# A change to a kernel

A Trainium2 kernel in Tile. Each change is traced through the code before it is run; then its result is given, and at the end why.

## The inputs

From the reference program:

~~~python
kernel_name = 'mk_hybrid_d1_jaxref_r4_6a0e86'
~~~

The reference program's inputs, by name, type and shape:

~~~text
L0_attn_a_x: float32 [4, 1024, 256]
L0_attn_a_w_qkv: float32 [768, 256]
L0_attn_a_w_gated: float32 [256, 256]
L0_attn_a_w_proj: float32 [256, 256]
L0_attn_a_gn_weight: float32 [256]
L0_attn_a_gn_bias: float32 [256]
L0_attn_b_time_maa_x: float32 [256]
L0_attn_b_time_maa_wkvrg: float32 [5, 256]
L0_attn_b_tm_w1: float32 [256, 160]
L0_attn_b_tm_w2: float32 [5, 32, 256]
L0_attn_b_time_decay: float32 [256]
L0_attn_b_td_w1: float32 [256, 64]
L0_attn_b_td_w2: float32 [64, 256]
L0_attn_b_time_faaaa: float32 [16, 16]
L0_attn_b_Wr: float32 [256, 256]
L0_attn_b_Wk: float32 [256, 256]
L0_attn_b_Wv: float32 [256, 256]
L0_attn_b_Wg: float32 [256, 256]
L0_attn_b_Wo: float32 [256, 256]
L0_attn_b_ln_w: float32 [256]
L0_attn_b_ln_b: float32 [256]
L0_ffn_Wg: float32 [8, 256]
L0_ffn_bg: float32 [8]
L0_ffn_w1: float32 [8, 512, 256]
L0_ffn_w2: float32 [8, 256, 256]
~~~

## The kernel

This version passes the check below. Parts that the changes do not touch are left out, as marked.

~~~python
from contextlib import ExitStack
import numpy as np
import concourse.bass as bass
import concourse.tile as tile
from concourse import mybir
from concourse.ap import dram_disjoint_views
from concourse._compat import with_exitstack
F32 = mybir.dt.float32
I32 = mybir.dt.int32
AF = mybir.ActivationFunctionType
ALU = mybir.AluOpType
AX = mybir.AxisListType
P = 128
B, T, C = 4, 1024, 256
KC = C // P
BLK = 512
NB = T // BLK
NT = BLK // P
H, D = 16, 16
GH = P // D
E = 8
DFF = 512
EPS = 1e-5
NEG = -3.0e38
GRP = 4
O_ID, O_CAUSAL, O_AVG, O_ONES, O_GAMMA = 0, 128, 256, 384, 512
O_HEAD = 768
O_PAR = O_HEAD + GH
O_KEY = O_PAR + 2
O_TRI = O_KEY + E
O_ALL = O_TRI + P
O_STEP = O_ALL + P
NTT = B * T // P
O_CHAIN = O_STEP + NTT
O_NUM = O_CHAIN + NTT * E
NSL = 2 * NTT + E - 1
N_CONST = O_NUM + NSL
V_GNW, V_GNB, V_MAAX, V_MAA, V_DECAY, V_U, V_LNW, V_LNB = 0, 1, 2, 3, 8, 9, 10, 11
N_VEC = 12
@with_exitstack
def hybrid_kernel(
    ctx: ExitStack,
    tc: tile.TileContext,
    x: bass.AP,
    rope: bass.AP,
    consts: bass.AP,
    vecs: bass.AP,
    w_qkv: bass.AP,
# ... lines 49 to 59 left out
    router: bass.AP,
    router_b: bass.AP,
    w1: bass.AP,
    w2: bass.AP,
    out: bass.AP,
):
    nc = tc.nc
    mm = nc.tensor.matmul
    keep = ctx.enter_context(tc.tile_pool(name="keep", bufs=1))
    small = ctx.enter_context(tc.tile_pool(name="small", bufs=4))
    ps = ctx.enter_context(tc.tile_pool(name="ps", bufs=4, space=bass.MemoryType.PSUM))
    ps2 = ctx.enter_context(tc.tile_pool(name="ps2", bufs=2, space=bass.MemoryType.PSUM))
    ps3 = ctx.enter_context(tc.tile_pool(name="ps3", bufs=2, space=bass.MemoryType.PSUM))
    def bank(pool, shape, name, tag):
        t = pool.tile([P, 512], F32, name=name, tag=tag)
        n = int(np.prod(shape[1:]))
        if len(shape) == 2:
            return t[:, :n]
        return t[:, :n].rearrange("p (a b) -> p a b", b=shape[2])
    def psum(shape, name):
        return bank(ps, shape, name, "mm")
    cst = keep.tile([P, N_CONST], F32, name="cst")
    nc.sync.dma_start(out=cst, in_=consts)
    res = {}
    def load_x(b):
        for k in range(NB):
            r = keep.tile([P, NT, C], F32, name=f"res{b}_{k}", tag=f"res{b}_{k}")
            nc.sync.dma_start(
                out=r, in_=x[b, k * BLK : (k + 1) * BLK, :].rearrange("(i p) c -> p i c", p=P)
            )
            res[b, k] = r
    load_x(0)
    vec = keep.tile([P, KC, N_VEC], F32, name="vec")
    nc.sync.dma_start(out=vec, in_=vecs.rearrange("p (k n) -> p k n", k=KC))
    ident = cst[:, O_ID : O_ID + P]
    causal = cst[:, O_CAUSAL : O_CAUSAL + P]
    avg = cst[:, O_AVG : O_AVG + P]
    ones = cst[:, O_ONES : O_ONES + P]
    gamma = cst[:, O_GAMMA : O_GAMMA + 2 * P].rearrange("p (g c) -> p g c", g=KC)
    heads = cst[:, O_HEAD : O_HEAD + GH]
# ... lines 100 to 102 left out
    before = cst[:, O_TRI : O_TRI + P]
# ... lines 104 to 107 left out
    mhalf = keep.tile([P, 64], F32, name="mhalf")
    nc.gpsimd.memset(mhalf, -0.5)
    def weight(src, name, pool=keep):
        n = src.shape[1]
        t = pool.tile([P, KC, n], F32, name=name)
        nc.sync.dma_start(out=t, in_=src.rearrange("(k p) n -> p k n", p=P))
        return t
    def inv_sqrt(o, var, n, name, scale=1.0):
        t = small.tile([P, n], F32, name=name, tag=f"var{n}", bufs=2)
        nc.gpsimd.tensor_scalar(t, var, scale, EPS, ALU.mult, ALU.add)
        nc.gpsimd.tensor_tensor(o, t, mhalf[:, :n], ALU.pow)
    def norm_t(r, xT, off, work, who, bufs=2):
        xns = []
        mv = small.tile([P, NT, 2], F32, name=f"{who}mv", tag="mv")
        for i in range(NT):
            st = small.tile([P, 6], F32, name=f"{who}st", tag="st")
            nc.vector.bn_stats(st, r[:, i, :])
            nc.vector.bn_aggr(mv[:, i, :], st)
        rstd = small.tile([P, NT], F32, name=f"{who}rstd", tag="rstd")
        inv_sqrt(rstd, mv[:, :, 1], NT, f"{who}ve")
        tp = [psum([P, BLK], f"{who}tp{k}") for k in range(KC)]
        for i in range(NT):
            xn = work.tile([P, C], F32, name=f"{who}xn", tag=f"{who}xn", bufs=bufs)
            xns.append(xn)
            nc.vector.tensor_scalar(
                xn, r[:, i, :], mv[:, i, 0:1], rstd[:, i : i + 1], ALU.subtract, ALU.mult
            )
            for k in range(KC):
                nc.tensor.transpose(
                    tp[k][:, i * P : (i + 1) * P], xn[:, k * P : (k + 1) * P], ident
                )
        for k in range(KC):
            nc.scalar.copy(xT[:, k, off : off + BLK], tp[k])
        return xns
    def retention(b, pa, wqkv, wgate, wproj, tab):
        xT, gT = [], []
        for k in range(NB):
            t = pa.tile([P, KC, BLK], F32, name="a_xT", tag="a_xT", bufs=3)
            norm_t(res[b, k], t, 0, pa, "a_")
            xT.append(t)
            g = pa.tile([P, KC, BLK], F32, name="a_gT", tag="a_gT", bufs=2)
# ... lines 149 to 155 left out
        yT = pa.tile([P, KC, T], F32, name="a_yT", tag="a_yT", bufs=1)
        stats = small.tile([P, KC, NB, 6], F32, name="a_stats", tag="a_stats", bufs=2)
        state = None
        for ch in range(T // P):
# ... lines 160 to 169 left out
            v = pa.tile([P, C], F32, name="a_v", tag="a_v", bufs=2)
            nc.scalar.copy(v, vp)
            t1 = pa.tile([P, 2 * C], F32, name="a_t1", tag="a_t1", bufs=2)
            t2 = pa.tile([P, 2 * C], F32, name="a_t2", tag="a_t2", bufs=2)
            qk = pa.tile([P, 2 * C], F32, name="a_qk", tag="a_qk", bufs=2)
# ... lines 175 to 181 left out
            qT = pa.tile([P, KC, P], F32, name="a_qT", tag="a_qT", bufs=2)
            kE = pa.tile([P, KC, P], F32, name="a_kE", tag="a_kE", bufs=2)
            kO = pa.tile([P, KC, P], F32, name="a_kO", tag="a_kO", bufs=2)
# ... lines 185 to 188 left out
            for j in range(4):
# ... lines 190 to 195 left out
                pt = pa.tile([P, 4, P], F32, name="a_pt", tag="a_pt", bufs=5)
# ... lines 197 to 212 left out
            if ch < T // P - 1:
# ... lines 214 to 217 left out
                new = pa.tile([P, KC, P], F32, name="a_state", tag="a_state", bufs=2)
                if state is None:
                    nc.vector.tensor_mul(new, kv, gamma)
                else:
                    ssum = pa.tile([P, KC, P], F32, name="a_ssum", tag="a_ssum", bufs=2)
# ... lines 223 to 225 left out
            y = pa.tile([P, C], F32, name="a_y", tag="a_y", bufs=2)
# ... lines 227 to 231 left out
        mv = small.tile([P, KC, 2], F32, name="a_gmv", tag="a_gmv", bufs=2)
# ... lines 233 to 236 left out
        mp = psum([P, KC], "a_mp")
        mm(mp, lhsT=avg, rhs=mv[:, :, 0], start=True, stop=True)
        mean = small.tile([P, KC], F32, name="a_mean", tag="a_mean", bufs=2)
        nc.vector.tensor_copy(mean, mp)
        dev = small.tile([P, KC], F32, name="a_dev", tag="a_dev", bufs=2)
        nc.vector.tensor_sub(dev, mv[:, :, 0], mean)
        nc.vector.tensor_mul(dev, dev, dev)
        spread = small.tile([P, KC], F32, name="a_spread", tag="a_spread", bufs=2)
        nc.vector.tensor_add(spread, dev, mv[:, :, 1])
        vp = psum([P, KC], "a_varp")
        mm(vp, lhsT=avg, rhs=spread, start=True, stop=True)
        var = small.tile([P, KC], F32, name="a_var", tag="a_var", bufs=2)
        nc.vector.tensor_copy(var, vp)
        rstd = small.tile([P, KC], F32, name="a_rs", tag="a_rs", bufs=2)
        inv_sqrt(rstd, var, KC, "a_gve")
        scale = small.tile([P, KC], F32, name="a_scale", tag="a_scale", bufs=2)
        nc.vector.tensor_mul(scale, rstd, vec[:, :, V_GNW])
        for k in range(NB):
            oT = pa.tile([P, KC, BLK], F32, name="a_oT", tag="a_xT", bufs=3)
            for g in range(KC):
                yn = pa.tile([P, BLK], F32, name="a_yn", tag="a_t1", bufs=2)
# ... lines 258 to 265 left out
            project(oT, wproj, res[b, k], "a_")
    def project(zT, w, r, who):
        for i in range(0, NT, 2):
            op = psum([P, 2, C], f"{who}op")
            for n in range(2):
                for c in range(KC):
                    mm(op[:, n, :], lhsT=zT[:, c, (i + n) * P : (i + n + 1) * P], rhs=w[:, c, :],
                       start=(c == 0), stop=(c == KC - 1))
            nc.vector.tensor_add(r[:, i : i + 2, :], op, r[:, i : i + 2, :])
    def moe(pm, last):
        def sm(shape, name, dt=F32):
            return pm.tile(shape, dt, name=name, tag=name, bufs=1)
        xns = []
        logit = sm([P, NTT, E], "m_logit")
        for bk in range(B * NB):
            r = res[bk // NB, bk % NB]
            tT = pm.tile([P, KC, BLK], F32, name="m_tT", tag="m_tT", bufs=2)
            xns += norm_t(r, tT, 0, pm, "m_", 4 * NB * B)
            lp = psum([P, NT, E], "m_lp")
            for i in range(NT):
                for c in range(KC):
                    mm(lp[:, i, :], lhsT=tT[:, c, i * P : (i + 1) * P], rhs=wr[:, c, :],
                       start=(c == 0), stop=(c == KC - 1))
            nc.vector.tensor_add(
                logit[:, bk * NT : (bk + 1) * NT, :], lp,
                bias.unsqueeze(1).to_broadcast([P, NT, E]),
            )
        def wide(t):
            return t.unsqueeze(2).to_broadcast([P, NTT, E])
        tops, hots = [], []
# ... lines 296 to 311 left out
        both = sm([P, NTT, E], "m_both")
        nc.vector.tensor_add(both, hots[0], hots[1])
        rp = psum([P, NTT * E], "m_rank")
        mm(rp, lhsT=before, rhs=both.rearrange("p i e -> p (i e)"), start=True, stop=True)
        np_ = psum([P, NTT * E], "m_count")
        mm(np_, lhsT=every, rhs=both.rearrange("p i e -> p (i e)"), start=True, stop=True)
# ... lines 318 to 324 left out
        more = sm([P, E, NTT], "m_more")
# ... lines 326 to 328 left out
        tiles = sm([P, E], "m_tiles")
# ... lines 330 to 338 left out
        of = sm([P, NSL], "m_of")
# ... lines 340 to 351 left out
        at = []
# ... lines 353 to 375 left out
        p2 = sm([P, NTT], "m_p2")
# ... lines 377 to 379 left out
        def fetch(j):
            if j % GRP == 0:
                n = min(GRP, NSL - j)
                t = pm.tile([P, GRP, C], F32, name="m_xg", tag="m_xg", bufs=2)
# ... lines 384 to 393 left out
            xt[j] = pm.tile([P, KC, P], F32, name="m_xt", tag="m_xt", bufs=2)
            nc.scalar.copy(xt[j], tp)
        def up(j):
            hp = psum([P, DFF], "m_hp")
            for c in range(KC):
                mm(hp, lhsT=xt[j][:, c, :],
                   rhs=w1a[:, bass.ds(ev[j], 1), c, :].rearrange("p o n -> p (o n)"),
                   start=(c == 0), stop=(c == KC - 1))
            sg = pm.tile([P, C], F32, name="m_sg", tag="m_sg", bufs=2)
            nc.scalar.activation(sg, hp[:, 0:C], AF.Silu)
            act[j] = pm.tile([P, C], F32, name="m_a", tag="m_a", bufs=2)
            nc.vector.tensor_mul(act[j], hp[:, C : 2 * C], sg)
        def turn(j):
            tp = bank(ps3, [P, KC, P], "m_atp", "p3")
            for c in range(KC):
                nc.tensor.transpose(tp[:, c, :], act[j][:, c * P : (c + 1) * P], ident)
            aT[j] = pm.tile([P, KC, P], F32, name="m_aT", tag="m_aT", bufs=2)
            nc.vector.tensor_copy(aT[j], tp)
        def down(j):
# ... lines 413 to 417 left out
            if j % GRP == 0:
                yg[j // GRP] = pm.tile([P, GRP, C], F32, name="m_yg", tag="m_yg", bufs=2)
            t = yg[j // GRP]
            nc.scalar.copy(t[:, j % GRP, :], op)
            if j % GRP == GRP - 1 or j == NSL - 1:
# ... lines 423 to 426 left out
                )
        def expert(j):
            ev[j] = nc.tensor.value_load(ofi[0:1, j : j + 1], min_val=0, max_val=E - 1)
        with tc.manual_schedule(engines={mybir.EngineType.PE}):
# ... lines 431 to 443 left out
        for i in range(NTT):
            b, k = divmod(i // NT, NB)
            for n in range(2):
                y = pm.tile([P, C], F32, name="m_y", tag="m_y", bufs=6)
# ... lines 448 to 452 left out
                nc.vector.scalar_tensor_tensor(
                    r, y, share[n][:, i : i + 1], r, ALU.mult, ALU.add
                )
            if last and i % NT == NT - 1:
                store(b, k)
    def store(b, k):
        nc.sync.dma_start(
            out=out[b, k * BLK : (k + 1) * BLK, :].rearrange("(i p) c -> p i c", p=P),
            in_=res[b, k],
        )
    def rwkv(b, pw, w):
        carry = pw.tile([P, KC, D], F32, name="w_carry", tag="w_carry", bufs=2)
        prev = None
        for k in range(NB):
            r = res[b, k]
            xT = pw.tile([P, KC, BLK + 1], F32, name="w_xT", tag="w_xT", bufs=2)
            if k == 0:
                nc.gpsimd.memset(xT[:, :, 0:1], 0.0)
            else:
                nc.gpsimd.tensor_copy(xT[:, :, 0:1], prev[:, :, BLK : BLK + 1])
            prev = xT
            norm_t(r, xT, 1, pw, "w_")
            now = xT[:, :, 1 : BLK + 1]
            sx = pw.tile([P, KC, BLK], F32, name="w_sx", tag="w_sx", bufs=1)
            nc.vector.tensor_sub(sx, xT[:, :, 0:BLK], now)
            def half(name):
                return pw.tile([P, BLK], F32, name=name, tag="w_t", bufs=3)
            def full(name, bufs=1, n=BLK):
                return pw.tile([P, KC, n], F32, name=name, tag=name, bufs=bufs)
            def mixed():
                return pw.tile([P, KC, BLK], F32, name="w_xf", tag="w_xf", bufs=2)
            xx = mixed()
            for c in range(KC):
                nc.vector.scalar_tensor_tensor(
                    xx[:, c, :], sx[:, c, :], vec[:, c, V_MAAX : V_MAAX + 1], now[:, c, :],
                    ALU.mult, ALU.add,
                )
            m0 = pw.tile([P, BLK], F32, name="w_m0", tag="w_m0", bufs=1)
            m1 = pw.tile([32, BLK], F32, name="w_m1", tag="w_m1", bufs=1)
            for dst, lo, n in ((m0, 0, P), (m1, P, 32)):
                mp = psum([P, BLK], "w_mp")
                for c in range(KC):
                    mm(mp[:n, :], lhsT=w["tm_w1"][:, c, lo : lo + n], rhs=xx[:, c, :],
                       start=(c == 0), stop=(c == KC - 1))
                nc.scalar.activation(dst, mp[:n, :], AF.Tanh)
            def mix(f):
                xf = mixed()
                rows = slice(32 * f, 32 * f + 32) if f < 4 else slice(0, 32)
                a, m = (w["tm_w2a"], m0) if f < 4 else (w["tm_w2b"], m1)
                for c in range(KC):
                    dp = psum([P, BLK], "w_dp")
                    mm(dp, lhsT=a[rows, c * P : (c + 1) * P], rhs=m[rows, :], start=True, stop=True)
                    t = half("w_dm")
                    nc.vector.scalar_tensor_tensor(
                        t, dp, vec[:, c, V_MAA + f : V_MAA + f + 1], sx[:, c, :], ALU.add, ALU.mult
                    )
                    nc.gpsimd.tensor_add(xf[:, c, :], t, now[:, c, :])
                return xf
            def projected(xf, wt, n, emit):
                for m in range(n):
                    pp = psum([P, BLK], "w_pp")
                    for c in range(KC):
                        mm(pp, lhsT=wt[:, c, m * P : (m + 1) * P], rhs=xf[:, c, :],
                           start=(c == 0), stop=(c == KC - 1))
                    emit(m, pp)
            xf = mix(0)
            tp = psum([P, BLK], "w_twp")
            for c in range(KC):
                mm(tp[:64, :], lhsT=w["td_w1"][:, c, :], rhs=xf[:, c, :],
                   start=(c == 0), stop=(c == KC - 1))
            tw = half("w_tw")
            nc.scalar.activation(tw[:64, :], tp[:64, :], AF.Tanh)
            wT = full("w_wT", n=BLK + 1)
            nc.gpsimd.memset(wT[:, :, 0:1], 1.0)
            for m in range(KC):
                wp = psum([P, BLK], "w_wp")
                mm(wp, lhsT=w["td_w2"][:, m * P : (m + 1) * P], rhs=tw[:64, :],
                   start=True, stop=True)
                ew = half("w_ew")
                nc.scalar.activation(ew, wp, AF.Exp, bias=vec[:, m, V_DECAY : V_DECAY + 1])
                nc.scalar.activation(wT[:, m, 1 : BLK + 1], ew, AF.Exp, scale=-1.0)
            kT, vT, rT, gT = full("w_kT"), full("w_vT"), full("w_rT"), full("w_gT")
            projected(mix(1), w["k"], KC, lambda m, p: nc.scalar.copy(kT[:, m, :], p))
            projected(mix(2), w["v"], KC, lambda m, p: nc.scalar.copy(vT[:, m, :], p))
            projected(mix(3), w["r"], KC, lambda m, p: nc.scalar.copy(rT[:, m, :], p))
            projected(mix(4), w["g"], KC,
                      lambda m, p: nc.scalar.activation(gT[:, m, :], p, AF.Silu))
            y = pw.tile([P, NT, C], F32, name="w_y", tag="w_y", bufs=1)
            for g in range(KC):
                ruk = half("w_ruk")
                nc.vector.scalar_tensor_tensor(
                    ruk, kT[:, g, :], vec[:, g, V_U : V_U + 1], rT[:, g, :], ALU.mult, ALU.mult
                )
                cp = psum([P, BLK], "w_cp")
                mm(cp, lhsT=ones, rhs=ruk, start=True, stop=True)
                bonus = half("w_bonus")
                nc.vector.tensor_mul(bonus, cp, vT[:, g, :])
                yp = bank(ps3, [P, NT, P], "w_yp", "p3")
                for i in range(NT):
                    mm(yp[:, i, :], lhsT=bonus[:, i * P : (i + 1) * P], rhs=ident,
                       start=(i == 0), stop=False)
                for n in range(D):
                    vb = bank(ps2, [P, BLK], "w_vb", "p2")
                    mm(vb, lhsT=w["pick"][:, n, :], rhs=vT[:, g, :], start=True, stop=True)
                    a = w["a"][n % len(w["a"])]
                    nc.vector.tensor_mul(a[:, 1 : BLK + 1], vb, kT[:, g, :])
                    s = pw.tile([P, BLK + 1], F32, name="w_s", tag="w_s", bufs=2)
                    nc.vector.tensor_tensor_scan(
                        s, wT[:, g, :], a, 0.0 if k == 0 else carry[:, g, n : n + 1],
                        ALU.mult, ALU.add,
                    )
                    if k < NB - 1:
                        nc.gpsimd.tensor_copy(carry[:, g, n : n + 1], s[:, BLK : BLK + 1])
                    rs = pw.tile([P, BLK], F32, name="w_rs", tag="w_rs", bufs=2)
                    nc.vector.tensor_mul(rs, s[:, 0:BLK], rT[:, g, :])
                    for i in range(NT):
                        mm(yp[:, i, n::D], lhsT=rs[:, i * P : (i + 1) * P], rhs=heads,
                           start=False, stop=(n == D - 1 and i == NT - 1))
                nc.scalar.copy(y[:, :, g * P : (g + 1) * P], yp)
            NH = NT * H
            y3 = y.rearrange("p i (h v) -> p (i h) v", v=D)
            tot = small.tile([P, NH], F32, name="w_tot", tag="w_tot", bufs=2)
            nc.vector.tensor_reduce(tot, y3, AX.X, ALU.add)
            yc = pw.tile([P, NT, C], F32, name="w_yc", tag="w_yc", bufs=1)
            c3 = yc.rearrange("p i (h v) -> p (i h) v", v=D)
            nc.vector.scalar_tensor_tensor(
                c3, tot.unsqueeze(2).to_broadcast([P, NH, D]), -1.0 / D, y3, ALU.mult, ALU.add
            )
            nc.scalar.activation(y, yc, AF.Square)
            sq = small.tile([P, NH], F32, name="w_sq", tag="w_sq", bufs=2)
            nc.vector.tensor_reduce(sq, y3, AX.X, ALU.add)
            rstd = small.tile([P, NH], F32, name="w_rstd", tag="w_rstd", bufs=2)
            inv_sqrt(rstd, sq, NH, "w_ve2", 1.0 / D)
            nc.vector.tensor_mul(c3, c3, rstd.unsqueeze(2).to_broadcast([P, NH, D]))
            zT = mixed()
            for g in range(KC):
                tp = psum([P, BLK], "w_tpy")
                for i in range(NT):
                    nc.tensor.transpose(
                        tp[:, i * P : (i + 1) * P], yc[:, i, g * P : (g + 1) * P], ident
                    )
                t = half("w_yl")
                nc.scalar.activation(
                    t, tp, AF.Identity, scale=vec[:, g, V_LNW : V_LNW + 1],
                    bias=vec[:, g, V_LNB : V_LNB + 1],
                )
                nc.vector.tensor_mul(zT[:, g, :], t, gT[:, g, :])
            project(zT, w["o"], r, "w_")
    xg_all = tc.dram_tile([NSL * P, C], F32, name="xg_all")
    yg_all = tc.dram_tile([NSL * P, C], F32, name="yg_all")
    xg_views = dram_disjoint_views(xg_all, 2 * NTT)
    wr = weight(router, "wr")
    bias = keep.tile([P, E], F32, name="bias")
    nc.sync.dma_start(out=bias, in_=router_b.partition_broadcast(P))
    w1a = keep.tile([P, E, KC, DFF], F32, name="w1a")
    w2a = keep.tile([P, E, KC, C], F32, name="w2a")
    with tc.tile_pool(name="pa", bufs=1) as pa:
        wqkv = weight(w_qkv, "wqkv", pa)
        wgate = weight(w_gated, "wgate", pa)
        tab = pa.tile([P, T // P, 2, 2 * C], F32, name="tab")
        for h in range(4):
# ... lines 614 to 616 left out
            )
        wproj = weight(w_proj, "wproj", pa)
        for b in range(1, B):
            load_x(b)
        for e in range(E):
            nc.sync.dma_start(out=w1a[:, e, :, :], in_=w1[e].rearrange("(k p) n -> p k n", p=P))
            nc.sync.dma_start(out=w2a[:, e, :, :], in_=w2[e].rearrange("(k p) n -> p k n", p=P))
        zero = pa.tile([P, GRP, C], F32, name="zero")
        nc.gpsimd.memset(zero, 0.0)
        for j0 in range(0, NSL, GRP):
            n = min(GRP, NSL - j0)
            nc.sync.dma_start(
                out=xg_all[j0 * P : (j0 + n) * P, :].rearrange("(j p) c -> p j c", p=P),
                in_=zero[:, 0:n, :],
            )
        for b in range(B):
            retention(b, pa, wqkv, wgate, wproj, tab)
    with tc.tile_pool(name="pm1", bufs=1) as pm:
        moe(pm, False)
    with tc.tile_pool(name="pw", bufs=1) as pw:
        w = {n: weight(s, f"w_{n}", pw) for n, s in
             (("tm_w1", tm_w1), ("td_w1", td_w1), ("k", w_k), ("v", w_v), ("r", w_r), ("g", w_g),
              ("o", w_o))}
        w["tm_w2a"] = pw.tile([P, C], F32, name="tm_w2a")
        nc.sync.dma_start(out=w["tm_w2a"], in_=tm_w2[0:P, :])
        w["tm_w2b"] = pw.tile([32, C], F32, name="tm_w2b")
        nc.sync.dma_start(out=w["tm_w2b"], in_=tm_w2[P : P + 32, :])
        w["td_w2"] = pw.tile([64, C], F32, name="td_w2")
        nc.sync.dma_start(out=w["td_w2"], in_=td_w2)
        w["pick"] = pw.tile([P, D, P], F32, name="pick")
        for n in range(D):
            nc.gpsimd.tensor_copy(
                w["pick"][:, n, :].rearrange("p (h k) -> p h k", k=D),
                ident.rearrange("p (h v) -> p h v", v=D)[:, :, n : n + 1]
                .to_broadcast([P, GH, D]),
            )
        w["a"] = []
        for n in range(2):
            a = pw.tile([P, BLK + 1], F32, name=f"w_a{n}")
            nc.gpsimd.memset(a[:, 0:1], 0.0)
            w["a"].append(a)
        for b in range(B):
            rwkv(b, pw, w)
    with tc.tile_pool(name="pm2", bufs=1) as pm:
        moe(pm, True)
def rope_tables():
    f = np.float32
    half = np.arange(0, D, 2, dtype=f)
    inv = (f(1.0) / f(10000.0) ** (half / f(D))).astype(f)
    t = np.arange(T, dtype=f)
    freq = np.repeat(t[:, None] * inv[None, :], 2, axis=-1).astype(f)
    sv = ((half + f(0.4 * D)) / f(1.4 * D)).astype(f)
    scale = np.repeat(sv[None, :] ** ((t - T // 2) / f(512.0))[:, None], 2, axis=-1)
    freq, scale = freq.astype(np.float64), scale.astype(np.float64)
    gamma = (f(1.0) - f(2.0) ** (f(-5.0) - np.arange(H, dtype=f))).astype(np.float64)
    pos = np.arange(T) % P
    up = gamma[None, :] ** pos[:, None]
    sign = np.where(np.arange(D) % 2 == 0, -1.0, 1.0)
    out = np.empty((T, 2, 2, H, D), np.float64)
    for j, (s, g) in enumerate(((scale * D**-0.5, up), (1.0 / scale, 1.0 / up))):
        out[:, 0, j] = (np.cos(freq) * s)[:, None, :] * g[:, :, None]
        out[:, 1, j] = (np.sin(freq) * s * sign)[:, None, :] * g[:, :, None]
    out = out.reshape(T // P, P, 2 * 2 * C).transpose(1, 0, 2)
    return np.ascontiguousarray(out.reshape(P, -1).astype(f))
def constants():
    c = np.zeros((P, N_CONST), np.float32)
    i = np.arange(P)
    block = i[:, None] // D == i[None, :] // D
# ... lines 685 to 693 left out
    c[:, O_PAR + 1] = (i // D) % 2 == 1
    c[:, O_KEY : O_KEY + E] = np.arange(E, 0, -1)
    c[:, O_TRI : O_TRI + P] = i[:, None] < i[None, :]
    c[:, O_ALL : O_ALL + P] = 1.0
    c[:, O_STEP : O_STEP + NTT] = P * np.arange(NTT)
    c[:, O_CHAIN : O_CHAIN + NTT * E] = np.arange(NTT * E) % NTT > 0
    c[:, O_NUM : O_NUM + NSL] = np.arange(NSL)
    return c
def kernel(**inputs):
    import concourse.bacc as bacc
    from concourse.bass_utils import run_bass_kernel_spmd
    g = {k: np.asarray(v) for k, v in inputs.items()}
    a, b, f = "L0_attn_a_", "L0_attn_b_", "L0_ffn_"
    rows = [g[a + "gn_weight"], g[a + "gn_bias"], g[b + "time_maa_x"], *g[b + "time_maa_wkvrg"],
            g[b + "time_decay"], g[b + "time_faaaa"].reshape(C), g[b + "ln_w"], g[b + "ln_b"]]
    vecs = np.stack(rows).reshape(N_VEC, KC, P).transpose(2, 1, 0).reshape(P, KC * N_VEC)
    given = {
        "x": g[a + "x"],
        "rope": rope_tables(),
        "consts": constants(),
        "vecs": vecs,
        "w_qkv": g[a + "w_qkv"].T,
        "w_gated": g[a + "w_gated"].T,
        "w_proj": g[a + "w_proj"].T,
        "tm_w1": g[b + "tm_w1"],
        "tm_w2": g[b + "tm_w2"].reshape(5 * 32, C),
        "td_w1": g[b + "td_w1"],
        "td_w2": g[b + "td_w2"],
        "w_r": g[b + "Wr"],
        "w_k": g[b + "Wk"],
        "w_v": g[b + "Wv"],
        "w_g": g[b + "Wg"],
        "w_o": g[b + "Wo"],
        "router": g[f + "Wg"].T,
        "router_b": g[f + "bg"],
        "w1": g[f + "w1"].transpose(0, 2, 1),
        "w2": g[f + "w2"].transpose(0, 2, 1),
    }
    nc = bacc.Bacc("TRN2", target_bir_lowering=False, num_devices=1)
    arrays, args = {}, {}
    for name, v in given.items():
        v = np.ascontiguousarray(v)
        arrays[f"in_{name}"] = v
        args[name] = nc.dram_tensor(
            f"in_{name}", v.shape, mybir.dt.from_np(v.dtype), kind="ExternalInput"
        ).ap()
    args["out"] = nc.dram_tensor("out_0", (B, T, C), F32, kind="ExternalOutput").ap()
    with tile.TileContext(nc) as tc:
        hybrid_kernel(tc, **args)
    r = run_bass_kernel_spmd(nc, [arrays], core_ids=[0])
    return r.results[0]["out_0"]
~~~

## The check

Each version is built for the chip and then run in the instruction-level simulator with its race detector on. The run must end, and the outputs must be finite and agree with the reference within bounds. A version can fail by a data race, a semaphore race, a deadlock, NaN or inf, wrong values, a read of memory that it has not written, or a refusal by the build. The simulator fills memory that was never written with NaN and refuses most reads of bytes that still belong to an earlier tile. Tile gives a tile its slot at its first write; tiles of one tag take their slots in the order in which the code first writes them, while other ready work may be reordered; a deadlock over slots is found when the kernel is built.

## Change 1, to the kernel above

~~~diff
--- before.py
+++ after.py
@@ -34,7 +34,15 @@
 O_CHAIN = O_STEP + NTT
 O_NUM = O_CHAIN + NTT * E
 NSL = 2 * NTT + E - 1
-N_CONST = O_NUM + NSL
+N_KEEP = O_NUM + NSL
+O_PICK = 0
+O_SEL = O_PICK + 4 * P
+O_SUM = O_SEL + 4 * 32
+O_CEN = O_SUM + P
+O_VAR = O_CEN + P
+O_REP = O_VAR + KC * 32
+N_MORE = O_REP + KC * P
+N_CONST = N_KEEP + N_MORE
 V_GNW, V_GNB, V_MAAX, V_MAA, V_DECAY, V_U, V_LNW, V_LNB = 0, 1, 2, 3, 8, 9, 10, 11
 N_VEC = 12
 @with_exitstack
@@ -67,9 +75,8 @@
     mm = nc.tensor.matmul
     keep = ctx.enter_context(tc.tile_pool(name="keep", bufs=1))
     small = ctx.enter_context(tc.tile_pool(name="small", bufs=4))
-    ps = ctx.enter_context(tc.tile_pool(name="ps", bufs=4, space=bass.MemoryType.PSUM))
-    ps2 = ctx.enter_context(tc.tile_pool(name="ps2", bufs=2, space=bass.MemoryType.PSUM))
-    ps3 = ctx.enter_context(tc.tile_pool(name="ps3", bufs=2, space=bass.MemoryType.PSUM))
+    def banks(name, bufs):
+        return tc.tile_pool(name=name, bufs=bufs, space=bass.MemoryType.PSUM)
     def bank(pool, shape, name, tag):
         t = pool.tile([P, 512], F32, name=name, tag=tag)
         n = int(np.prod(shape[1:]))
@@ -78,8 +85,8 @@
         return t[:, :n].rearrange("p (a b) -> p a b", b=shape[2])
     def psum(shape, name):
         return bank(ps, shape, name, "mm")
-    cst = keep.tile([P, N_CONST], F32, name="cst")
-    nc.sync.dma_start(out=cst, in_=consts)
+    cst = keep.tile([P, N_KEEP], F32, name="cst")
+    nc.sync.dma_start(out=cst, in_=consts[:, 0:N_KEEP])
     res = {}
     def load_x(b):
         for k in range(NB):
@@ -275,6 +282,11 @@
     def moe(pm, last):
         def sm(shape, name, dt=F32):
             return pm.tile(shape, dt, name=name, tag=name, bufs=1)
+        w1a = pm.tile([P, E, KC, DFF], F32, name="w1a")
+        w2a = pm.tile([P, E, KC, C], F32, name="w2a")
+        for e in range(E):
+            nc.sync.dma_start(out=w1a[:, e, :, :], in_=w1[e].rearrange("(k p) n -> p k n", p=P))
+            nc.sync.dma_start(out=w2a[:, e, :, :], in_=w2[e].rearrange("(k p) n -> p k n", p=P))
         xns = []
         logit = sm([P, NTT, E], "m_logit")
         for bk in range(B * NB):
@@ -460,153 +472,187 @@
             out=out[b, k * BLK : (k + 1) * BLK, :].rearrange("(i p) c -> p i c", p=P),
             in_=res[b, k],
         )
-    def rwkv(b, pw, w):
-        carry = pw.tile([P, KC, D], F32, name="w_carry", tag="w_carry", bufs=2)
-        prev = None
-        for k in range(NB):
-            r = res[b, k]
-            xT = pw.tile([P, KC, BLK + 1], F32, name="w_xT", tag="w_xT", bufs=2)
-            if k == 0:
-                nc.gpsimd.memset(xT[:, :, 0:1], 0.0)
-            else:
-                nc.gpsimd.tensor_copy(xT[:, :, 0:1], prev[:, :, BLK : BLK + 1])
-            prev = xT
-            norm_t(r, xT, 1, pw, "w_")
-            now = xT[:, :, 1 : BLK + 1]
-            sx = pw.tile([P, KC, BLK], F32, name="w_sx", tag="w_sx", bufs=1)
-            nc.vector.tensor_sub(sx, xT[:, :, 0:BLK], now)
-            def half(name):
-                return pw.tile([P, BLK], F32, name=name, tag="w_t", bufs=3)
-            def full(name, bufs=1, n=BLK):
-                return pw.tile([P, KC, n], F32, name=name, tag=name, bufs=bufs)
-            def mixed():
-                return pw.tile([P, KC, BLK], F32, name="w_xf", tag="w_xf", bufs=2)
-            xx = mixed()
+    def rwkv(b, k, pw, w, vbank, ybank, link):
+        r = res[b, k]
+        xT = pw.tile([P, KC, BLK + 1], F32, name="w_xT", tag="w_xT", bufs=2)
+        if k == 0:
+            nc.gpsimd.memset(xT[:, :, 0:1], 0.0)
+        else:
+            nc.gpsimd.tensor_copy(xT[:, :, 0:1], link["x"][:, :, BLK : BLK + 1])
+        link["x"] = xT
+        norm_t(r, xT, 1, pw, "w_")
+        now = xT[:, :, 1 : BLK + 1]
+        sx = pw.tile([P, KC, BLK], F32, name="w_sx", tag="w_sx", bufs=1)
+        nc.gpsimd.tensor_sub(sx, xT[:, :, 0:BLK], now)
+        def half(name):
+            return pw.tile([P, BLK], F32, name=name, tag="w_t", bufs=4)
+        def full(name, bufs=2, n=BLK):
+            return pw.tile([P, KC, n], F32, name=name, tag=name, bufs=bufs)
+        def mixed():
+            return pw.tile([P, KC, BLK], F32, name="w_xf", tag="w_xf", bufs=2)
+        xx = mixed()
+        for c in range(KC):
+            nc.vector.scalar_tensor_tensor(
+                xx[:, c, :], sx[:, c, :], vec[:, c, V_MAAX : V_MAAX + 1], now[:, c, :],
+                ALU.mult, ALU.add,
+            )
+        m0 = pw.tile([P, BLK], F32, name="w_m0", tag="w_m0", bufs=1)
+        m1 = pw.tile([32, BLK], F32, name="w_m1", tag="w_m1", bufs=1)
+        for dst, lo, n in ((m0, 0, P), (m1, P, 32)):
+            mp = psum([P, BLK], "w_mp")
             for c in range(KC):
+                mm(mp[:n, :], lhsT=w["tm_w1"][:, c, lo : lo + n], rhs=xx[:, c, :],
+                   start=(c == 0), stop=(c == KC - 1))
+            nc.scalar.activation(dst, mp[:n, :], AF.Tanh)
+        def mix(f):
+            xf = mixed()
+            rows = slice(32 * f, 32 * f + 32) if f < 4 else slice(0, 32)
+            a, m = (w["tm_w2a"], m0) if f < 4 else (w["tm_w2b"], m1)
+            for c in range(KC):
+                dp = psum([P, BLK], "w_dp")
+                mm(dp, lhsT=a[rows, c * P : (c + 1) * P], rhs=m[rows, :], start=True, stop=True)
+                t = half("w_dm")
                 nc.vector.scalar_tensor_tensor(
-                    xx[:, c, :], sx[:, c, :], vec[:, c, V_MAAX : V_MAAX + 1], now[:, c, :],
-                    ALU.mult, ALU.add,
-                )
-            m0 = pw.tile([P, BLK], F32, name="w_m0", tag="w_m0", bufs=1)
-            m1 = pw.tile([32, BLK], F32, name="w_m1", tag="w_m1", bufs=1)
-            for dst, lo, n in ((m0, 0, P), (m1, P, 32)):
-                mp = psum([P, BLK], "w_mp")
+                    t, dp, vec[:, c, V_MAA + f : V_MAA + f + 1], sx[:, c, :], ALU.add, ALU.mult
+                )
+                nc.gpsimd.tensor_add(xf[:, c, :], t, now[:, c, :])
+            return xf
+        def projected(xf, wt, n, emit):
+            for m in range(n):
+                pp = psum([P, BLK], "w_pp")
                 for c in range(KC):
-                    mm(mp[:n, :], lhsT=w["tm_w1"][:, c, lo : lo + n], rhs=xx[:, c, :],
+                    mm(pp, lhsT=wt[:, c, m * P : (m + 1) * P], rhs=xf[:, c, :],
                        start=(c == 0), stop=(c == KC - 1))
-                nc.scalar.activation(dst, mp[:n, :], AF.Tanh)
-            def mix(f):
-                xf = mixed()
-                rows = slice(32 * f, 32 * f + 32) if f < 4 else slice(0, 32)
-                a, m = (w["tm_w2a"], m0) if f < 4 else (w["tm_w2b"], m1)
-                for c in range(KC):
-                    dp = psum([P, BLK], "w_dp")
-                    mm(dp, lhsT=a[rows, c * P : (c + 1) * P], rhs=m[rows, :], start=True, stop=True)
-                    t = half("w_dm")
-                    nc.vector.scalar_tensor_tensor(
-                        t, dp, vec[:, c, V_MAA + f : V_MAA + f + 1], sx[:, c, :], ALU.add, ALU.mult
+                emit(m, pp)
+        xf = mix(0)
+        tp = psum([P, BLK], "w_twp")
+        for c in range(KC):
+            mm(tp[:64, :], lhsT=w["td_w1"][:, c, :], rhs=xf[:, c, :],
+               start=(c == 0), stop=(c == KC - 1))
+        tw = half("w_tw")
+        nc.scalar.activation(tw[:64, :], tp[:64, :], AF.Tanh)
+        wT = full("w_wT", n=BLK + 1)
+        nc.gpsimd.memset(wT[:, :, 0:1], 1.0)
+        for m in range(KC):
+            wp = psum([P, BLK], "w_wp")
+            mm(wp, lhsT=w["td_w2"][:, m * P : (m + 1) * P], rhs=tw[:64, :],
+               start=True, stop=True)
+            ew = half("w_ew")
+            nc.scalar.activation(ew, wp, AF.Exp, bias=vec[:, m, V_DECAY : V_DECAY + 1])
+            nc.scalar.activation(wT[:, m, 1 : BLK + 1], ew, AF.Exp, scale=-1.0)
+        kT, vT, rT, gT = full("w_kT"), full("w_vT"), full("w_rT"), full("w_gT")
+        projected(mix(2), w["v"], KC, lambda m, p: nc.scalar.copy(vT[:, m, :], p))
+        projected(mix(1), w["k"], KC, lambda m, p: nc.scalar.copy(kT[:, m, :], p))
+        projected(mix(3), w["r"], KC, lambda m, p: nc.scalar.copy(rT[:, m, :], p))
+        projected(mix(4), w["g"], KC,
+                  lambda m, p: nc.scalar.activation(gT[:, m, :], p, AF.Silu))
+        yield
+        old = link["carry"] if k > 0 else None
+        carry = link["carry"] = pw.tile([P, KC, 4, 4], F32, name="w_carry", tag="w_carry", bufs=2)
+        ys = []
+        for g in range(KC):
+            ruk = half("w_ruk")
+            nc.vector.scalar_tensor_tensor(
+                ruk, kT[:, g, :], vec[:, g, V_U : V_U + 1], rT[:, g, :], ALU.mult, ALU.mult
+            )
+            cp = psum([P, BLK], "w_cp")
+            mm(cp, lhsT=w["sum"], rhs=ruk, start=True, stop=True)
+            bonus = half("w_bonus")
+            nc.vector.tensor_mul(bonus, cp, vT[:, g, :])
+            yp = bank(ybank, [P, BLK], "w_yp", "yp")
+            for q in range(4):
+                mm(yp[32 * q : 32 * q + 32, :], lhsT=ident[:, 32 * q : 32 * q + 32], rhs=bonus,
+                   start=True, stop=False, skip_group_check=True)
+            for i in range(4):
+                vb = vbank.tile([P, 4, BLK], F32, name="w_vb", tag="w_vb")
+                for q in range(4):
+                    rows = slice(32 * q, 32 * q + 32)
+                    mm(vb[:, q, :], lhsT=w["pick"][rows, i, :], rhs=vT[rows, g, :],
+                       start=True, stop=True)
+                a = w["a"][i % 2]
+                nc.vector.tensor_mul(
+                    a[:, :, 1 : BLK + 1], vb,
+                    kT[:, g, :].unsqueeze(1).to_broadcast([P, 4, BLK]),
+                )
+                s = pw.tile([P, 4, BLK + 1], F32, name="w_s", tag="w_s", bufs=3)
+                for q in range(4):
+                    nc.vector.tensor_tensor_scan(
+                        s[:, q, :], wT[:, g, :], a[:, q, :],
+                        0.0 if old is None else old[:, g, i, q : q + 1], ALU.mult, ALU.add,
                     )
-                    nc.gpsimd.tensor_add(xf[:, c, :], t, now[:, c, :])
-                return xf
-            def projected(xf, wt, n, emit):
-                for m in range(n):
-                    pp = psum([P, BLK], "w_pp")
-                    for c in range(KC):
-                        mm(pp, lhsT=wt[:, c, m * P : (m + 1) * P], rhs=xf[:, c, :],
-                           start=(c == 0), stop=(c == KC - 1))
-                    emit(m, pp)
-            xf = mix(0)
-            tp = psum([P, BLK], "w_twp")
-            for c in range(KC):
-                mm(tp[:64, :], lhsT=w["td_w1"][:, c, :], rhs=xf[:, c, :],
-                   start=(c == 0), stop=(c == KC - 1))
-            tw = half("w_tw")
-            nc.scalar.activation(tw[:64, :], tp[:64, :], AF.Tanh)
-            wT = full("w_wT", n=BLK + 1)
-            nc.gpsimd.memset(wT[:, :, 0:1], 1.0)
-            for m in range(KC):
-                wp = psum([P, BLK], "w_wp")
-                mm(wp, lhsT=w["td_w2"][:, m * P : (m + 1) * P], rhs=tw[:64, :],
-                   start=True, stop=True)
-                ew = half("w_ew")
-                nc.scalar.activation(ew, wp, AF.Exp, bias=vec[:, m, V_DECAY : V_DECAY + 1])
-                nc.scalar.activation(wT[:, m, 1 : BLK + 1], ew, AF.Exp, scale=-1.0)
-            kT, vT, rT, gT = full("w_kT"), full("w_vT"), full("w_rT"), full("w_gT")
-            projected(mix(1), w["k"], KC, lambda m, p: nc.scalar.copy(kT[:, m, :], p))
-            projected(mix(2), w["v"], KC, lambda m, p: nc.scalar.copy(vT[:, m, :], p))
-            projected(mix(3), w["r"], KC, lambda m, p: nc.scalar.copy(rT[:, m, :], p))
-            projected(mix(4), w["g"], KC,
-                      lambda m, p: nc.scalar.activation(gT[:, m, :], p, AF.Silu))
-            y = pw.tile([P, NT, C], F32, name="w_y", tag="w_y", bufs=1)
+                if k < NB - 1:
+                    nc.scalar.copy(
+                        carry[:, g, i, :].unsqueeze(2), s[:, :, BLK : BLK + 1]
+                    )
+                nc.gpsimd.tensor_mul(
+                    s[:, :, 0:BLK], s[:, :, 0:BLK],
+                    rT[:, g, :].unsqueeze(1).to_broadcast([P, 4, BLK]),
+                )
+                for q in range(4):
+                    mm(yp[32 * q : 32 * q + 32, :], lhsT=w["sel"][:, i, :], rhs=s[:, q, 0:BLK],
+                       start=False, stop=(i == 3), skip_group_check=True)
+            y = half("w_y")
+            nc.scalar.copy(y, yp)
+            ys.append(y)
+            if g == 0:
+                yield
+        sq = mixed()
+        cen = mixed()
+        for g in range(KC):
+            yc = psum([P, BLK], "w_yc")
+            mm(yc, lhsT=w["centre"], rhs=ys[g], start=True, stop=True)
+            nc.scalar.copy(cen[:, g, :], yc)
+            nc.scalar.activation(sq[:, g, :], yc, AF.Square)
+        vp = psum([P, P], "w_varp")
+        for i in range(NT):
             for g in range(KC):
-                ruk = half("w_ruk")
-                nc.vector.scalar_tensor_tensor(
-                    ruk, kT[:, g, :], vec[:, g, V_U : V_U + 1], rT[:, g, :], ALU.mult, ALU.mult
-                )
-                cp = psum([P, BLK], "w_cp")
-                mm(cp, lhsT=ones, rhs=ruk, start=True, stop=True)
-                bonus = half("w_bonus")
-                nc.vector.tensor_mul(bonus, cp, vT[:, g, :])
-                yp = bank(ps3, [P, NT, P], "w_yp", "p3")
-                for i in range(NT):
-                    mm(yp[:, i, :], lhsT=bonus[:, i * P : (i + 1) * P], rhs=ident,
-                       start=(i == 0), stop=False)
-                for n in range(D):
-                    vb = bank(ps2, [P, BLK], "w_vb", "p2")
-                    mm(vb, lhsT=w["pick"][:, n, :], rhs=vT[:, g, :], start=True, stop=True)
-                    a = w["a"][n % len(w["a"])]
-                    nc.vector.tensor_mul(a[:, 1 : BLK + 1], vb, kT[:, g, :])
-                    s = pw.tile([P, BLK + 1], F32, name="w_s", tag="w_s", bufs=2)
-                    nc.vector.tensor_tensor_scan(
-                        s, wT[:, g, :], a, 0.0 if k == 0 else carry[:, g, n : n + 1],
-                        ALU.mult, ALU.add,
-                    )
-                    if k < NB - 1:
-                        nc.gpsimd.tensor_copy(carry[:, g, n : n + 1], s[:, BLK : BLK + 1])
-                    rs = pw.tile([P, BLK], F32, name="w_rs", tag="w_rs", bufs=2)
-                    nc.vector.tensor_mul(rs, s[:, 0:BLK], rT[:, g, :])
-                    for i in range(NT):
-                        mm(yp[:, i, n::D], lhsT=rs[:, i * P : (i + 1) * P], rhs=heads,
-                           start=False, stop=(n == D - 1 and i == NT - 1))
-                nc.scalar.copy(y[:, :, g * P : (g + 1) * P], yp)
-            NH = NT * H
-            y3 = y.rearrange("p i (h v) -> p (i h) v", v=D)
-            tot = small.tile([P, NH], F32, name="w_tot", tag="w_tot", bufs=2)
-            nc.vector.tensor_reduce(tot, y3, AX.X, ALU.add)
-            yc = pw.tile([P, NT, C], F32, name="w_yc", tag="w_yc", bufs=1)
-            c3 = yc.rearrange("p i (h v) -> p (i h) v", v=D)
+                mm(vp[32 * i : 32 * i + 32, :], lhsT=w["var"][:, g, :],
+                   rhs=sq[:, g, i * P : (i + 1) * P], start=(g == 0), stop=(g == KC - 1),
+                   skip_group_check=True)
+        rstd = w["rstd"][k % 2]
+        rsqrt(vp, pw, rstd)
+        zT = mixed()
+        for g in range(KC):
+            rp = psum([P, BLK], "w_rp")
+            mm(rp, lhsT=w["rep"][:, g, :], rhs=rstd, start=True, stop=True)
+            t = half("w_yn")
+            nc.vector.tensor_mul(t, cen[:, g, :], rp)
+            t2 = half("w_yl")
+            nc.scalar.activation(
+                t2, t, AF.Identity, scale=w["lnw"][:, g, :], bias=w["lnb"][:, g, :]
+            )
+            nc.gpsimd.tensor_mul(zT[:, g, :], t2, gT[:, g, :])
+        project(zT, w["o"], r, "w_")
+    def rsqrt(var, pool, out):
+        def t(name, dt=F32):
+            return pool.tile([P, P], dt, name=name, tag=name, bufs=2)
+        x = t("q_x")
+        nc.vector.tensor_scalar_add(x, var, EPS)
+        h = t("q_h", I32)
+        nc.vector.tensor_single_scalar(h, x.bitcast(I32), 1, op=ALU.logical_shift_right)
+        y = t("q_y")
+        nc.vector.tensor_scalar(y.bitcast(I32), h, -1, 0x5F3759DF, ALU.mult, ALU.add)
+        for last in (False, False, True):
+            e = t("q_e")
+            nc.vector.scalar_tensor_tensor(e, y, -0.5, y, ALU.mult, ALU.mult)
+            nc.vector.tensor_mul(e, e, x)
+            if not last:
+                n = t("q_y")
+                nc.vector.scalar_tensor_tensor(n, e, 1.5, y, ALU.add, ALU.mult)
+                y = n
+        for i in range(4):
+            rows = slice(32 * i, 32 * i + 32)
             nc.vector.scalar_tensor_tensor(
-                c3, tot.unsqueeze(2).to_broadcast([P, NH, D]), -1.0 / D, y3, ALU.mult, ALU.add
+                out[rows, i * P : (i + 1) * P], e[rows, :], 1.5, y[rows, :], ALU.add, ALU.mult
             )
-            nc.scalar.activation(y, yc, AF.Square)
-            sq = small.tile([P, NH], F32, name="w_sq", tag="w_sq", bufs=2)
-            nc.vector.tensor_reduce(sq, y3, AX.X, ALU.add)
-            rstd = small.tile([P, NH], F32, name="w_rstd", tag="w_rstd", bufs=2)
-            inv_sqrt(rstd, sq, NH, "w_ve2", 1.0 / D)
-            nc.vector.tensor_mul(c3, c3, rstd.unsqueeze(2).to_broadcast([P, NH, D]))
-            zT = mixed()
-            for g in range(KC):
-                tp = psum([P, BLK], "w_tpy")
-                for i in range(NT):
-                    nc.tensor.transpose(
-                        tp[:, i * P : (i + 1) * P], yc[:, i, g * P : (g + 1) * P], ident
-                    )
-                t = half("w_yl")
-                nc.scalar.activation(
-                    t, tp, AF.Identity, scale=vec[:, g, V_LNW : V_LNW + 1],
-                    bias=vec[:, g, V_LNB : V_LNB + 1],
-                )
-                nc.vector.tensor_mul(zT[:, g, :], t, gT[:, g, :])
-            project(zT, w["o"], r, "w_")
     xg_all = tc.dram_tile([NSL * P, C], F32, name="xg_all")
     yg_all = tc.dram_tile([NSL * P, C], F32, name="yg_all")
     xg_views = dram_disjoint_views(xg_all, 2 * NTT)
     wr = weight(router, "wr")
     bias = keep.tile([P, E], F32, name="bias")
     nc.sync.dma_start(out=bias, in_=router_b.partition_broadcast(P))
-    w1a = keep.tile([P, E, KC, DFF], F32, name="w1a")
-    w2a = keep.tile([P, E, KC, C], F32, name="w2a")
-    with tc.tile_pool(name="pa", bufs=1) as pa:
+    with tc.tile_pool(name="pa", bufs=1) as pa, banks("ps", 4) as ps, banks("ps2", 2) as ps2, \
+            banks("ps3", 2) as ps3:
         wqkv = weight(w_qkv, "wqkv", pa)
         wgate = weight(w_gated, "wgate", pa)
         tab = pa.tile([P, T // P, 2, 2 * C], F32, name="tab")
@@ -618,9 +664,6 @@
         wproj = weight(w_proj, "wproj", pa)
         for b in range(1, B):
             load_x(b)
-        for e in range(E):
-            nc.sync.dma_start(out=w1a[:, e, :, :], in_=w1[e].rearrange("(k p) n -> p k n", p=P))
-            nc.sync.dma_start(out=w2a[:, e, :, :], in_=w2[e].rearrange("(k p) n -> p k n", p=P))
         zero = pa.tile([P, GRP, C], F32, name="zero")
         nc.gpsimd.memset(zero, 0.0)
         for j0 in range(0, NSL, GRP):
@@ -631,33 +674,74 @@
             )
         for b in range(B):
             retention(b, pa, wqkv, wgate, wproj, tab)
-    with tc.tile_pool(name="pm1", bufs=1) as pm:
+    with tc.tile_pool(name="pm1", bufs=1) as pm, banks("ps", 4) as ps, banks("ps2", 2) as ps2, \
+            banks("ps3", 2) as ps3:
         moe(pm, False)
-    with tc.tile_pool(name="pw", bufs=1) as pw:
+    with tc.tile_pool(name="pw", bufs=1) as pw, banks("ps", 3) as ps, banks("vb", 1) as vbank, \
+            banks("yp", 1) as ybank:
+        more = pw.tile([P, N_MORE], F32, name="more")
+        nc.sync.dma_start(out=more, in_=consts[:, N_KEEP:N_CONST])
+        def cols(o, n, k=None):
+            t = more[:, o : o + n * (k or 1)]
+            return t if k is None else t.rearrange("p (k n) -> p k n", k=k)
         w = {n: weight(s, f"w_{n}", pw) for n, s in
-             (("tm_w1", tm_w1), ("td_w1", td_w1), ("k", w_k), ("v", w_v), ("r", w_r), ("g", w_g),
-              ("o", w_o))}
+             (("tm_w1", tm_w1), ("td_w1", td_w1), ("k", w_k), ("r", w_r))}
+        w["pick"], w["sel"] = cols(O_PICK, P, 4), cols(O_SEL, 32, 4)
+        w["sum"], w["centre"] = cols(O_SUM, P), cols(O_CEN, P)
+        w["var"], w["rep"] = cols(O_VAR, 32, KC), cols(O_REP, P, KC)
         w["tm_w2a"] = pw.tile([P, C], F32, name="tm_w2a")
         nc.sync.dma_start(out=w["tm_w2a"], in_=tm_w2[0:P, :])
         w["tm_w2b"] = pw.tile([32, C], F32, name="tm_w2b")
         nc.sync.dma_start(out=w["tm_w2b"], in_=tm_w2[P : P + 32, :])
         w["td_w2"] = pw.tile([64, C], F32, name="td_w2")
         nc.sync.dma_start(out=w["td_w2"], in_=td_w2)
-        w["pick"] = pw.tile([P, D, P], F32, name="pick")
-        for n in range(D):
-            nc.gpsimd.tensor_copy(
-                w["pick"][:, n, :].rearrange("p (h k) -> p h k", k=D),
-                ident.rearrange("p (h v) -> p h v", v=D)[:, :, n : n + 1]
-                .to_broadcast([P, GH, D]),
-            )
+        for n, src in (("v", w_v), ("g", w_g)):
+            t = pw.tile([P, KC, C], F32, name=f"w_{n}")
+            flat = pw.tile([P, KC, C], F32, name=f"w_{n}0", tag="w_xf", bufs=2)
+            nc.sync.dma_start(out=flat, in_=src.rearrange("(k p) n -> p k n", p=P))
+            for c in range(KC):
+                for g in range(KC):
+                    nc.gpsimd.tensor_copy(
+                        t[:, c, g * P : (g + 1) * P].rearrange("p (q i h) -> p q i h", q=4, i=4),
+                        flat[:, c, g * P : (g + 1) * P].rearrange(
+                            "p (h i q) -> p q i h", i=4, q=4),
+                    )
+            w[n] = t
+        w["o"] = pw.tile([P, KC, C], F32, name="w_o")
+        ln = pw.tile([P, KC, N_VEC], F32, name="w_ln")
+        for q in range(4):
+            for i in range(4):
+                rows = slice(32 * q + GH * i, 32 * q + GH * (i + 1))
+                nc.sync.dma_start(
+                    out=w["o"][rows, :, :],
+                    in_=w_o.rearrange("(g h n) c -> n h g c", g=KC, n=D)[4 * i + q],
+                )
+                nc.sync.dma_start(
+                    out=ln[rows, :, :],
+                    in_=vecs.rearrange("(h n) (k m) -> n h k m", n=D, k=KC)[4 * i + q],
+                )
+        w["lnw"], w["lnb"] = ln[:, :, V_LNW : V_LNW + 1], ln[:, :, V_LNB : V_LNB + 1]
         w["a"] = []
         for n in range(2):
-            a = pw.tile([P, BLK + 1], F32, name=f"w_a{n}")
-            nc.gpsimd.memset(a[:, 0:1], 0.0)
+            a = pw.tile([P, 4, BLK + 1], F32, name=f"w_a{n}")
+            nc.gpsimd.memset(a[:, :, 0:1], 0.0)
             w["a"].append(a)
-        for b in range(B):
-            rwkv(b, pw, w)
-    with tc.tile_pool(name="pm2", bufs=1) as pm:
+        w["rstd"] = []
+        for n in range(2):
+            t = pw.tile([P, BLK], F32, name=f"w_rstd{n}")
+            nc.gpsimd.memset(t, 0.0)
+            w["rstd"].append(t)
+        link = {}
+        todo = [rwkv(b, k, pw, w, vbank, ybank, link) for b in range(B) for k in range(NB)]
+        next(todo[0])
+        for j, block in enumerate(todo):
+            next(block)
+            if j + 1 < len(todo):
+                next(todo[j + 1])
+            for _ in block:
+                pass
+    with tc.tile_pool(name="pm2", bufs=1) as pm, banks("ps", 4) as ps, banks("ps2", 2) as ps2, \
+            banks("ps3", 2) as ps3:
         moe(pm, True)
 def rope_tables():
     f = np.float32
@@ -698,6 +782,21 @@
     c[:, O_STEP : O_STEP + NTT] = P * np.arange(NTT)
     c[:, O_CHAIN : O_CHAIN + NTT * E] = np.arange(NTT * E) % NTT > 0
     c[:, O_NUM : O_NUM + NSL] = np.arange(NSL)
+    m = c[:, N_KEEP:]
+    head, part = i % GH, i // GH % 4
+    for j in range(4):
+        m[:, O_PICK + j * P : O_PICK + (j + 1) * P] = (
+            (part == j)[:, None] & (head[:, None] == i[None, :] // D))
+        r = np.arange(32)
+        m[:, O_SEL + j * 32 : O_SEL + (j + 1) * 32] = (
+            (i[:, None] // D == r[None, :] % GH) & (r[None, :] // GH == j))
+    m[:, O_SUM : O_SUM + P] = i[:, None] // D == head[None, :]
+    same = head[:, None] == head[None, :]
+    m[:, O_CEN : O_CEN + P] = np.eye(P) - same / D
+    for g in range(KC):
+        m[:, O_VAR + g * 32 : O_VAR + (g + 1) * 32] = (
+            (head + GH * g)[:, None] == np.arange(32)[None, :]) / D
+        m[:, O_REP + g * P : O_REP + (g + 1) * P] = (i % 32)[:, None] == (head + GH * g)[None, :]
     return c
 def kernel(**inputs):
     import concourse.bacc as bacc
~~~

### Trace

1. The diff, in order.
 - Constants: `N_KEEP` replaces the old `N_CONST`; six tables follow it, `N_MORE` columns.
 - Pools: `ps`, `ps2` and `ps3` become per-phase through `banks`; `cst` holds only `N_KEEP` columns.
 - `moe`: `w1a` and `w2a` move from `keep` into `pm`, with their loads.
 - `rwkv`: a generator with two yields. It has a permuted v layout, four-bank `vb`, quadrant-wise `yp`, in-place `s`, `carry` through `link`, tags `w_t` (4), `w_s` (3), `w_xf` (2), and a new `rsqrt`.
 - `pw` setup: column-permuted `w_v` and `w_g`, row-permuted `w_o` and `ln`, `w["rstd"]`, and the driver loop.
 - `constants()`: fills the six tables.

2. Names. `psum` reads `ps`, while `moe` and retention use `ps2` and `ps3`. These remain locals of `hybrid_kernel`, rebound by each `with` that names them, and closures look them up when called. Generators run inside the `pw` block, so `psum` there gets the three-buffer pool. `up` is nested in `moe` and finds the new `w1a`. The body of `down` is partly left out; it too is nested where `w2a` is local.

3. PSUM count. The other phases use 4+2+2 = 8 banks. In `pw`, `ps` has 3, `vb` is `[P, 4, BLK]` in fp32 = 8 KiB = 4 banks, and `yp` has 1: again 8. Each `vb[:, q, :]` is 2 KiB, exactly one bank, so no matmul straddles banks.

4. SBUF in the `pw` phase, in bytes. `more` is 1216 columns = 4864, weights with `ln` about 15200, `w_a` 16416, `w_rstd` 4096, `w_xT` 8208, `w_sx` 4096, `w_t` 8192, the five `full` tags 40976, `w_xf` 8192, `m0` and `m1` 4096, `w_s` 24624, `q_*` 4096, `w_xn` 2048: about 145 KB. The printed `keep` is about 39 KB (`res` 32768, `cst` 5604) now that 48 KiB have left it. That stays well under 208 KiB, with room for `small`. In `moe` the 48 KiB only change pools.

5. Permutation. The copy into `w[n]` maps old column h*16+4i+q to new column 32q+8i+h. So partition p of `vT` has head p%8 and part (p//8)%4 = i, which are `head` and `part` in `constants()`. Take i=1, q=2: `pick` over rows 64..95 keeps part 1, rows 72..79, and sends head h to columns 16h..16h+15. That is v index 4*1+2 = 6, in the layout `kT` still has. Corner i=3, q=3 uses rows 120..127, index 15. `sel[:, i, :]` sums each head's 16 rows into row 8i+h, landing at `yp` row 32q+8i+h. The same numbering holds.

6. Row-permuted loads. `w_o.rearrange(...)[4 * i + q]` gives `[8, KC, C]` for rows 32q+8i onward; `vecs` gives `[8, KC, N_VEC]` likewise. The 16 pairs cover all 128 partitions, so neither `w["o"]` nor `ln` has an unwritten row. `gT` comes from the permuted `w_g`; `zT`, `gT` and `w["o"]` agree.

7. Does `start=True` for one quadrant of `yp` erase another's sum? The Trainium skill's PSUM page states that a first matmul clears written bits over the bank only for the 32-partition quadrants it writes. Each `yp` start writes one whole quadrant of 32 rows, and later `sel` matmuls cover the same 32 rows and 512 columns. Sums survive. `vp` starts each quadrant at g=0 and finishes it at g=1; all 128 rows are written, rows 16..31 of each quadrant with zeros.

8. Do the `vb` matmuls collide? They are different row tiles (K=32 at 0, 32, 64, 96). The same page warns against two row tiles in one bank; here row tile q writes bank q alone. The next i needs the single `vb` slot, hence the release after the `a` multiply. `yp` uses K=128 with different column tiles, which that page allows in one bank.

9. Scan. `a[:, :, 0:1]` is zeroed once and never overwritten, and `wT` column 0 is 1, so `s[:, q, 0]` equals the initial value and column t is the state before token t. The ScalarE carry copy reads column 512 while GpSimd rewrites 0..511: disjoint. At k=0 `old` is None; k=1 reads the k=0 tile, written for both g and all i. The k=1 carry tile is neither written nor read. All `tensor_tensor_scan` SBUF inputs start at partition 0.

10. Slots under the generator order: stage 1 of block 0, g=0 of block 0, stage 1 of block 1, g=1 and tail of block 0, and so on; the final trip skips the next stage.
 - `w_t`: `ys[0]` is held across the next stage 1. There `w_dm` needs one more at a time and `tw` plus `ew` two, so at most three of four are pinned. Would rotation onto `ys[0]` block? Slots come from a free pool at first write, so the others circulate. The tail pins `ys[0]` and `ys[1]`, then frees both after `w_yc`.
 - `w_xf`: `cen` and `sq` fill both slots; `zT` takes the slot of `sq` after the variance matmuls, none of which waits on `zT`. Stage 1's last `xf` is released by projections emitted earlier.
 - `full` tags: block j+2 writes first after block j's last read of `gT` is emitted. Two suffice.
 - `ps`: `norm_t` holds two of three; elsewhere one at a time is enough.

11. `rsqrt`. `x` takes one PSUM input. The shift is on raw bits; `h * -1 + 0x5F3759DF` passes through fp32, losing low bits near 2^31, roughly 128 units in the seed. Three Newton steps, the last one writing `out`, take a seed error of about 3% to below fp32 rounding. Zero rows give about 316, finite. `q_y` has two slots for y and n; the third finds the first released.

12. `out[rows, i * P : ...]` fills a diagonal block; the rest of `w_rstd` was set to zero and stays so. `rep` selects p%32 == head+8g, so four quadrants add one live value and three zeros, and rows 16..31 meet zero weights. `centre` is symmetric with 16 members per head, and `var` divides by 16: the old normalization and EPS.

13. Engine legality: GpSimd touches only `xT`, `now`, `s`, `rT`, `t2`, `gT` and weight tiles, all SBUF. VectorE instructions have at most one PSUM tensor (`vb`, `cp`, `rp`, `dp`). In `rsqrt`, `e[rows, :]` and `y[rows, :]` begin in the same quadrant. `skip_group_check` is a builder argument on which the Trainium skill does not speak.

14. Weighing. No fault was established. The riskiest access is the quadrant-wise accumulation in `yp`, closed by `start=True` on a full 32-row quadrant before its `sel` matmuls; next is `ys[0]` held over a yield, closed by `bufs=4` from a free pool. Residual risk is a builder refusal of an operand form such as `bitcast`. The forecast is that the version passes.

Verdict before the run: it passes the check (chance of passing: 80 in 100).

### Result

The version passed the check. It also gave the right result on a Trainium2 chip.

## Why change 1 passed

A near version failed with a data race:

~~~text
PsumBankConflict: PSUM bank conflict (core 0): PE WRITE(w_rp_7305) and the earlier PE WRITE(w_rp_7305) both use PSUM bank 0, partitions 0-31, and nothing orders them: the earlier instruction is PE instruction #2506 and engine PE is only synchronized with PE instructions through #2502. PSUM collision: two Tensor Engine matmuls from different row tiles (stationary operands at SBUF partitions 0 and 32, tiling mode 32x128) write the same PSUM bank quadrant (partitions 0-127 and 0-127) without ordering. The PE array runs different row tiles of one tiling mode concurrently; on trn2 this is NRT error 1004 (PSUM_COLLISION) at 4 or more fp32 columns per matmul and silently wrong sums at 1-2 columns.
[cut]
~~~

From that version to this one:

~~~diff
--- before.py
+++ after.py
@@ -610,12 +610,10 @@
                    rhs=sq[:, g, i * P : (i + 1) * P], start=(g == 0), stop=(g == KC - 1),
                    skip_group_check=True)
-        rstd = rsqrt(vp, pw)
+        rstd = w["rstd"][k % 2]
+        rsqrt(vp, pw, rstd)
         zT = mixed()
         for g in range(KC):
             rp = psum([P, BLK], "w_rp")
-            for i in range(NT):
-                rows = slice(32 * i, 32 * i + 32)
-                mm(rp[:, i * P : (i + 1) * P], lhsT=w["rep"][rows, g, :], rhs=rstd[rows, :],
-                   start=True, stop=True)
+            mm(rp, lhsT=w["rep"][:, g, :], rhs=rstd, start=True, stop=True)
             t = half("w_yn")
             nc.vector.tensor_mul(t, cen[:, g, :], rp)
@@ -626,5 +624,5 @@
             nc.gpsimd.tensor_mul(zT[:, g, :], t2, gT[:, g, :])
         project(zT, w["o"], r, "w_")
-    def rsqrt(var, pool):
+    def rsqrt(var, pool, out):
         def t(name, dt=F32):
             return pool.tile([P, P], dt, name=name, tag=name, bufs=2)
@@ -635,12 +633,17 @@
         y = t("q_y")
         nc.vector.tensor_scalar(y.bitcast(I32), h, -1, 0x5F3759DF, ALU.mult, ALU.add)
-        for _ in range(4):
+        for last in (False, False, True):
             e = t("q_e")
             nc.vector.scalar_tensor_tensor(e, y, -0.5, y, ALU.mult, ALU.mult)
             nc.vector.tensor_mul(e, e, x)
-            n = t("q_y")
-            nc.vector.scalar_tensor_tensor(n, e, 1.5, y, ALU.add, ALU.mult)
-            y = n
-        return y
+            if not last:
+                n = t("q_y")
+                nc.vector.scalar_tensor_tensor(n, e, 1.5, y, ALU.add, ALU.mult)
+                y = n
+        for i in range(4):
+            rows = slice(32 * i, 32 * i + 32)
+            nc.vector.scalar_tensor_tensor(
+                out[rows, i * P : (i + 1) * P], e[rows, :], 1.5, y[rows, :], ALU.add, ALU.mult
+            )
     xg_all = tc.dram_tile([NSL * P, C], F32, name="xg_all")
     yg_all = tc.dram_tile([NSL * P, C], F32, name="yg_all")
@@ -724,4 +727,9 @@
             nc.gpsimd.memset(a[:, :, 0:1], 0.0)
             w["a"].append(a)
+        w["rstd"] = []
+        for n in range(2):
+            t = pw.tile([P, BLK], F32, name=f"w_rstd{n}")
+            nc.gpsimd.memset(t, 0.0)
+            w["rstd"].append(t)
         link = {}
         todo = [rwkv(b, k, pw, w, vbank, ybank, link) for b in range(B) for k in range(NB)]
~~~

The place most exposed is the spreading of `rstd` back over the partitions in `rp`. The near version did this with four matmuls per `rp`: `lhsT=w["rep"][rows, g, :]`, `rhs=rstd[rows, :]`, rows starting at 0, 32, 64, 96, each writing its own 128 columns of one bank on all partitions. Those are four row tiles into one bank. The message names exactly this: "PE WRITE(w_rp_7305)" twice, stationary operands "at SBUF partitions 0 and 32", bank 0, nothing ordering them. The rule stands in the message and on the Trainium skill's PSUM page: different row tiles may not access one PSUM bank at the same time, and disjoint columns do not help.

This version issues one matmul, `mm(rp, lhsT=w["rep"][:, g, :], rhs=rstd, start=True, stop=True)`, K=128, so a single row tile. For that, `rstd` became a `[P, BLK]` tile zeroed once, and `rsqrt` writes only the four diagonal blocks `out[rows, i * P : (i + 1) * P]`; the zeros keep the full contraction exact.

The row-tiled group that change 1 adds, `pick[rows, i, :]`, writes `vb[:, q, :]`, one 2 KiB bank per q. `yp` and `vp` use K=128 and differ in output quadrant, whose written bits are cleared separately.

The trace in hindsight. Step 8 states the deciding rule but tests only `vb` and `yp`; step 12 checks the values of the `rp` matmul, not its row tiles, and step 14 ranks `yp` first. False in its lists: step 13. GpSimd also touches `sx`, `xf`, `wT`, `zT`, the `w_dm` tile and the tiles of `inv_sqrt`, and VectorE also reads PSUM in `vp` and in `op` of `project`; all of these are legal, so its conclusion stands. Step 4, "the printed `keep` is about 39 KB (`res` 32768": `res` is 8 tiles of 4*256*4 = 4096 bytes, 32768, correct. Step 10 rests on "Slots come from a free pool"; steps 2 and 4 touch left-out lines. The result settles the doubt over `bitcast` and `skip_group_check`.

To carry over. When a change splits a matmul's contraction into 32-row slices, check that no two row tiles of one tiling mode write the same PSUM bank quadrant without ordering; disjoint columns of one bank are not enough.
